# A change to a kernel

A Trainium2 kernel in raw Bass. Each change is traced through the code before it is run; then its result is given, and at the end why.

## The inputs

From the reference program:

~~~python
kernel_name = 'mk_flamingo_gated_d1_seqx_r4_ab3ac4'
~~~

The reference program's inputs, by name, type and shape:

~~~text
x: float32 [4, 512, 512]
ctx_2048: float32 [4, 512, 512]
g_xattn: float32 [1]
g_ffn: float32 [1]
L0_ffn_Wg: float32 [512, 8]
L0_ffn_w1: float32 [8, 512, 2048]
L0_ffn_w2: float32 [8, 2048, 512]
~~~

## The kernel

This version passes the check below. Parts that the changes do not touch are left out, as marked.

~~~python
from contextlib import ExitStack
import concourse.bass as bass
from concourse import mybir
F32 = mybir.dt.float32
F16 = mybir.dt.float16
I32 = mybir.dt.int32
ALU = mybir.AluOpType
ACT = mybir.ActivationFunctionType
X = mybir.AxisListType.X
P = 128
B, T, D = 4, 512, 512
E, F = 8, 2048
S = B * T
C = 640
MT = T // P
NT = S // P
KD = D // P
NF = F // P
NS = C // P
WIDE = 512
FULL = WIDE // P
REST = C - WIDE
EPS = 1e-5
FP8_MAX = 448.0
ACT_EPS, W_EPS = 1e-4, 1e-6
EXPONENT = 0x7F800000
TOP_MANTISSA = 0x00400000
SNAP = 2.0 ** 20
SNAP_MIN = 1.5 * 2.0 ** 14
W_TOP = 32.0
W_LEAST = 2.0 ** -100
GATE_SCALE = 2.0 ** 14
SKIP = 4096.0
def need(eng, sem, value):
    if not isinstance(value, int) or value > 0:
        eng.wait_ge(sem, value)
def alone(eng, sem):
    eng.sem_inc(sem, 1)
class Chain:
    def __init__(self, eng, sem, base, steps):
        self.eng, self.sem, self.base, self.steps, self.n = eng, sem, base, steps, 0
    def step(self, ins):
        ins.then_inc(self.sem, 1)
        self.n += 1
        self.eng.wait_ge(self.sem, self.base + self.n)
    def end(self):
        assert self.n == self.steps, (self.n, self.steps)
def build(nc, x, ctx_in, g_xattn, g_ffn, wg, w1, w2, out, xsplit):
    with ExitStack() as stack:
        def sb(name, shape, dt):
            return stack.enter_context(nc.sbuf_tensor(name, shape, dt))
        def ps(name, shape, dt):
            return stack.enter_context(nc.psum_tensor(name, shape, dt))
        def sem(name):
            return stack.enter_context(nc.semaphore(name))
# ... lines 56 to 65 left out
        w1_split = sb("w1_split", [P, 2, KD, F], F16)
        KB = 256
        region = sb("region", [P, 102 * KB], F32)
        def cut(start_kib, kib, dt=F32):
            piece = region[:, start_kib * KB:(start_kib + kib) * KB]
            return piece if dt == F32 else piece.bitcast(dt)
        w2_split = cut(0, 32, F16).rearrange("p (h f d) -> p h f d", h=2, f=NF)
        hidden = cut(32, 40, F16).rearrange("p (h f c) -> p h f c", h=2, f=NF)
        xT = cut(72, 10, F16).rearrange("p (j c) -> p j c", j=2 * KD)
        x_slots = cut(82, 10, F16).rearrange("p (s c) -> p s c", s=NS)
        acc = cut(92, 10).rearrange("p (s d) -> p s d", s=NS)
# ... lines 77 to 89 left out
        ident16 = sb("ident16", [P, P], F16)
        before = sb("before", [P, P], F16)
        ones16 = sb("ones16", [P, P], F16)
# ... lines 93 to 120 left out
        loads = sb("loads", [P, E], I32)
# ... lines 122 to 128 left out
        empty = sb("empty", [P, NS], F32)
        row_next = sb("row_next", [P, NS], I32)
        back_next = sb("back_next", [P, NS], I32)
        back_now = sb("back_now", [P, NS], I32)
        gate_next = sb("gate_next", [P, NS], F32)
        gate_now = sb("gate_now", [P, NS], F32)
        top1 = sb("top1", [P, NF], F32)
        top2 = sb("top2", [P, KD], F32)
        peak = sb("peak", [P, 2], F32)
        peak_all = sb("peak_all", [P, 2], F32)
        unit = sb("unit", [P, 2], F32)
        w_scale = sb("w_scale", [P, 2], F32)
        w_unscale = sb("w_unscale", [P, 2], F32)
        above = cut(32, 4).rearrange("p (i e f) -> p i e f", i=NT, e=E)
        equal = cut(36, 4).rearrange("p (i e f) -> p i e f", i=NT, e=E)
        mm1 = [ps(f"mm1_{i}", [P, 2, 512], F32) for i in range(2)]
        mm2 = [ps(f"mm2_{i}", [P, D], F32) for i in range(2)]
        marks_ps = ps("marks_ps", [P, 512], F32)
        xT_ps = ps("xT_ps", [P, 2 * KD, P], F16)
        def products(f):
            return mm1[f % 2][:, :, :].rearrange("p c h -> p (c h)")[:, 0:C]
        turn = [mm1[k // 2][:, k % 2, :] for k in range(KD)]
        prod = [mm2[0][:, :], mm2[1][:, :], xT_ps[:, :, :].rearrange("p j t -> p (j t)").bitcast(F32), marks_ps[:, :]]
        xT_banks = [xT_ps, mm2[0][:, :].bitcast(F16).rearrange("p (j t) -> p j t", j=2 * KD)]
        gates_ps = turn[0][0:E, :]
        logit_ps = turn[1][:, 0:MT * E].rearrange("p (m e) -> p m e", m=MT)
        within_ps = marks_ps[:, 0:NT * E].rearrange("p (i e) -> p i e", i=NT)
# ... lines 156 to 159 left out
        x_up_ready x_upped c_up_ready c_upped x_rounded ln1 var1 std1_ready centred ctop ctop_all xq_ready cq_ready xT_turned cT_turned xqT_ready
        cqT_ready prod_done prod_read ln2 var2 std2_ready norm_scale xn_ready xn_hi split_ready
        xnT_turned xnT_ready gates_done gates_kept logits_done logits_read route exp_in exp_out chosen_ready counts_done loads_ready
        pool_passed dve_passed pe_passed picked onehot_ready found_done found_read idx_ready
        peak1_in peak1_out peak2_in peak2_out scale1_ready scale2_ready scaling
        peaked now_ready w1_hi w1_lo w2_hi w2_lo mm1_done hidden_hi hidden_done mm2_done combined
        turned_slots xT_ready""".split()
        q = {n: sem(n) for n in names}
        w1_in = [q[f"w1_in{k}"] for k in range(KD)]
        w2_in = [q[f"w2_in{k}"] for k in range(KD)]
        x_got = [sem(f"x_got{s}") for s in range(NS)]
        acc_got = [sem(f"acc_got{s}") for s in range(NS)]
        rows_back = [sem(f"rows_back{s}") for s in range(NS)]
        LN1_STEPS, LN1_HEAD, LN2_STEPS = 19, 2, 7
        FIND_STEPS, SCALE_STEPS = 3, 3
        WF = NF // KD
        block = stack.enter_context(nc.Block())
        @block.sync
        def _(sp):
            sp.dma_start(x_all[:, 0:MT, :], x_t[:, 0:MT, :]).then_inc(q["x_first"], 16)
            sp.dma_start(cq.rearrange("p (m d) -> p m d", m=MT), ctx_t[0]).then_inc(q["ctx_landed"], 16)
            sp.dma_start(x_all[:, MT:NT, :], x_t[:, MT:NT, :]).then_inc(q["x_rest"], 16)
            def load_w1(e, after):
                for k in range(KD):
                    if after is not None:
                        sp.wait_ge(q["w1_lo"], after + k + 1)
                    sp.dma_start(w1_stage[:, k, :], w1_t[e, :, k, :]).then_inc(w1_in[k], 16)
            def load_w2(e, after):
                for k in range(KD):
                    if after is not None:
                        sp.wait_ge(q["w2_lo"], after + WF * (k + 1))
                    sp.dma_start(w2_stage[:, WF * k:WF * (k + 1), :],
                                 w2_t[e, :, WF * k:WF * (k + 1), :]).then_inc(w2_in[k], 16)
            def load_context(b):
                sp.wait_ge(q["cT_turned"], b * KD)
                sp.dma_start(cq.rearrange("p (m d) -> p m d", m=MT), ctx_t[b]).then_inc(q["ctx_landed"], 16)
            def store(b):
                sp.wait_ge(q["split_ready"], b + 1)
                sp.dma_start(out_t[b], x_all[:, bass.ds(b * MT, MT), :]).then_inc(q["rows_out"], 16)
                sp.dma_start(xsplit_t[b], xn_split.rearrange("p m h d -> p m (h d)")).then_inc(q["split_out"], 16)
                sp.wait_ge(q["split_out"], 16 * b + 16)
                sp.sem_inc(q["split_free"], 1)
            sp.sem_inc(q["split_free"], 1)
            load_context(1)
            load_w1(0, None)
            load_w2(0, None)
            with nc.sync.Fori(1, B - 1) as b:
                load_context(b + 1)
                store(b - 1)
            store(B - 2)
            store(B - 1)
            sp.wait_ge(x_got[NS - 1], 16)
            with nc.sync.Fori(0, E - 1) as e:
                load_w1(e + 1, e * KD)
                load_w2(e + 1, e * NF)
        @block.gpsimd
        def _(pool):
# ... lines 217 to 234 left out
            def context_peaks(b):
                pool.wait_ge(q["ctop"], b + 1)
                alone(pool, q["pool_passed"])
                nc.gpsimd.partition_all_reduce(c_all[:, :], c_top[:, :], P,
                                               bass.bass_isa.ReduceOp.max).then_inc(q["ctop_all"], 1)
            def low_rows(b):
                pool.wait_ge(q["xn_hi"], b + 1)
                alone(pool, q["pool_passed"])
                nc.gpsimd.tensor_tensor(xn_split[:, :, 1, :], xn[:, :, :], xn_split[:, :, 0, :],
                                        ALU.subtract).then_inc(q["split_ready"], 1)
            def context_up(b):
                pool.wait_ge(q["c_up_ready"], b + 1)
                alone(pool, q["pool_passed"])
                parts = cq.rearrange("p (j d) -> p j d", d=P)
                nc.gpsimd.tensor_tensor(parts, parts, c_up[:, :].unsqueeze(2).broadcast_to([P, MT * KD, P]),
                                        ALU.mult).then_inc(q["c_upped"], 1)
            for b in range(2):
                context_peaks(b)
# ... lines 253 to 257 left out
            def weight_peak(j, n):
                pool.wait_ge(q[f"peak{j + 1}_in"], n + 1)
                alone(pool, q["pool_passed"])
                nc.gpsimd.partition_all_reduce(peak_all[:, j:j + 1], peak[:, j:j + 1], P,
                                               bass.bass_isa.ReduceOp.max).then_inc(q[f"peak{j + 1}_out"], 1)
            def gather_x(n):
                pool.wait_ge(q["idx_ready"], n + 1)
                alone(pool, q["pool_passed"])
                for s in range(NS):
                    pool.indirect_dma_start(
                        x_slots[:, s, :], None, xsplit,
                        bass.IndirectOffsetOnAxis(ap=row_next[:, s:s + 1], axis=0)).then_inc(x_got[s], 16)
            def gather_acc():
                for s in range(NS):
                    pool.indirect_dma_start(
                        acc[:, s, :], None, out_rows,
                        bass.IndirectOffsetOnAxis(ap=row_next[:, s:s + 1], axis=0)).then_inc(acc_got[s], 16)
            def scatter(e, s):
                pool.wait_ge(q["combined"], e * NS + s + 2)
                alone(pool, q["pool_passed"])
                pool.indirect_dma_start(
                    out_rows, bass.IndirectOffsetOnAxis(ap=back_now[:, s:s + 1], axis=0), acc[:, s, :], None,
                    bounds_check=S - 1, oob_is_err=False).then_inc(rows_back[s], 16)
            low_rows(B - 2)
            weight_peak(0, 0)
            low_rows(B - 1)
            weight_peak(1, 0)
            pool.wait_ge(q["rows_out"], 16 * B)
            pool.wait_ge(q["split_out"], 16 * B)
            gather_x(0)
            gather_acc()
            with nc.gpsimd.Fori(0, E - 1) as e:
                weight_peak(0, e + 1)
                gather_x(e + 1)
                for s in range(KD - 1):
                    scatter(e, s)
                weight_peak(1, e + 1)
                for s in range(KD - 1, NS):
                    scatter(e, s)
                for s in range(NS):
                    pool.wait_ge(rows_back[s], 16 * e + 16)
                    alone(pool, q["pool_passed"])
                gather_acc()
            for s in range(NS):
                scatter(E - 1, s)
            for s in range(NS):
                pool.wait_ge(rows_back[s], 16 * E)
        @block.tensor
        def _(pe):
            def turn_inputs(b):
                pe.wait_ge(q["cq_ready"], b + 1)
                for k in range(KD):
                    for m in range(MT):
                        mm = pe.transpose(turn[k][:, m * P:(m + 1) * P], cq[:, (m * KD + k) * P:(m * KD + k + 1) * P],
                                          ident32[:, :])
                    mm.then_inc(q["cT_turned"], 1)
                pe.wait_ge(q["xq_ready"], b + 1)
                for k in range(KD):
                    pe.wait_ge(q["cqT_ready"], b * KD + k + 1)
                    for m in range(MT):
                        mm = pe.transpose(turn[k][:, m * P:(m + 1) * P], xq[:, (m * KD + k) * P:(m * KD + k + 1) * P],
                                          ident32[:, :])
                    mm.then_inc(q["xT_turned"], 1)
                pe.wait_ge(q["xqT_ready"], b * KD + KD)
            def attend(b):
                for m in range(MT):
                    need(pe, q["prod_read"], (b - 1) * MT + m + 1)
                    for k in range(KD):
                        mm = pe.matmul(prod[m], xqT[:, k, m * P:(m + 1) * P], cqT[:, k, :],
                                       start=(k == 0), stop=(k == KD - 1))
                    mm.then_inc(q["prod_done"], 1)
            def turn_logits(b):
                pe.wait_ge(q["gates_kept"], b + 1)
                alone(pe, q["pe_passed"])
                for m in range(MT):
                    mm = pe.transpose(logit_ps[:, m, :], gates[:, m * P:(m + 1) * P], ident32[0:E, 0:E])
                mm.then_inc(q["logits_done"], 1)
            def router(b, first=False):
                pe.wait_ge(q["xn_ready"], b + 1)
                for k in range(KD):
                    for m in range(MT):
                        mm = pe.transpose(turn[k][:, m * P:(m + 1) * P], xn[:, m, k * P:(k + 1) * P], ident32[:, :])
                    mm.then_inc(q["xnT_turned"], 1)
                pe.wait_ge(q["xnT_ready"], b * KD + KD)
                if not first:
                    turn_logits(b - 1)
                for k in range(KD):
                    mm = pe.matmul(gates_ps, wg_sb[:, k, :], xnT[:, k, :], start=(k == 0), stop=(k == KD - 1))
                mm.then_inc(q["gates_done"], 1)
            pe.wait_ge(q["consts"], 1)
            def logits_taken(b):
                pe.wait_ge(q["gates_kept"], b + 1)
                pe.wait_ge(q["logits_read"], b + 1)
# ... lines 351 to 367 left out
            pe.matmul(marks_ps[:, 0:NT * E], before[:, :], flat, start=True, stop=True)
            pe.matmul(mm1[0][:, 0, 0:NT * E], ones16[:, :], flat, start=True, stop=True).then_inc(q["counts_done"], 1)
            def find(n, i):
                if i == 0:
                    pe.wait_ge(q["found_read"], n + 1)
                pe.wait_ge(q["onehot_ready"], n * NT + i + 1)
                for s in range(NS):
                    mm = pe.matmul(found_ps[:, s, :], onehot[:, i % 2, s * P:(s + 1) * P], marks_now[:, i, :],
                                   start=(i == 0 and s == 0), stop=(i == NT - 1), skip_group_check=True)
                mm.then_inc(q["found_done"], 1)
            def turn_slots(n, s, into=xT_ps, free=None):
                pe.wait_ge(x_got[s], 16 * n + 16)
                need(pe, q["xT_ready"], n * NS + s if free is None else free)
                for j in range(2 * KD):
                    mm = pe.transpose(into[:, j, :], x_slots[:, s, j * P:(j + 1) * P], ident16[:, :])
                mm.then_inc(q["turned_slots"], 1)
            for i in range(NT):
                find(0, i)
            for s in range(NS):
                turn_slots(0, s, xT_banks[s % 2], s - 1)
            def expert(e, last, rest):
                pe.wait_ge(q["w1_lo"], e * KD + KD)
                pe.wait_ge(q["xT_ready"], e * NS + NS)
                blocks = [(0, WIDE)] + ([(WIDE, rest)] if rest else [])
                for f in range(NF):
                    pe.wait_ge(q["hidden_done"], e * NF + f + 1)
                    cols = slice(f * P, (f + 1) * P)
                    for k in range(KD):
                        for wh, xh in ((0, 0), (0, 1), (1, 0)):
                            for start, size in blocks:
                                mm = pe.matmul(products(f)[:, start:start + size], w1_split[:, wh, k, cols],
                                               xT[:, xh * KD + k, start:start + size],
                                               start=(k == 0 and wh + xh == 0), stop=(k == KD - 1 and wh == 1))
                    mm.then_inc(q["mm1_done"], 1)
                    if not last:
                        find(e + 1, f)
                for s in range(NS if rest else FULL):
                    if s != 1:
                        pe.wait_ge(q["combined"], e * NS + max(s, 1))
                    for f in range(NF):
                        if not last and f % (NF // 2) == 0 and 3 <= 2 * s + f // (NF // 2) < 3 + NS:
                            turn_slots(e + 1, 2 * s + f // (NF // 2) - 3)
                        if s == 0:
                            pe.wait_ge(q["w2_lo"], e * NF + f + 1)
                            pe.wait_ge(q["hidden_done"], e * NF + f + 3)
                        for hh, wh in ((0, 0), (0, 1), (1, 0)):
                            mm = pe.matmul(mm2[s % 2][:, :], hidden[:, hh, f, s * P:(s + 1) * P], w2_split[:, wh, f, :],
                                           start=(f == 0 and hh + wh == 0), stop=(f == NF - 1 and hh == 1))
                    mm.then_inc(q["mm2_done"], 1)
                if not rest:
                    pe.wait_ge(q["combined"], e * NS + FULL)
                    pe.matmul(mm2[FULL % 2][:, 0:E], ident16[:, :], ones16[:, 0:E], start=True,
                              stop=True).then_inc(q["mm2_done"], 1)
            def expert_by_load(e, last):
                load = pe.value_load(loads[0:1, bass.ds(e, 1)], min_val=0, max_val=S)
                with pe.If(load <= WIDE):
                    expert(e, last, 0)
                with pe.Else():
                    with pe.If(load <= WIDE + REST // 2):
                        expert(e, last, REST // 2)
                    with pe.Else():
                        expert(e, last, REST)
            pe.wait_ge(q["loads_ready"], 1)
            with nc.tensor.Fori(0, E - 1) as e:
                expert_by_load(e, False)
            expert_by_load(E - 1, True)
        @block.scalar
        def _(act):
            act.sem_inc(q["logits_read"], 1)
            def x_tile(b, m):
                return x_all[:, bass.ds(b * MT + m, 1), :].rearrange("p o d -> p (o d)")
            def split_w1(n, k):
                act.wait_ge(q["scale1_ready"], n + 1)
                nc.scalar.activation(w1_split[:, 0, k, :], w1_stage[:, k, :], ACT.Copy,
                                     scale=w_scale[:, 0:1]).then_inc(q["w1_hi"], 1)
            def copy_turned(b, turned, done, dst):
                for k in range(KD):
                    act.wait_ge(turned, b * KD + k + 1)
                    nc.scalar.activation(dst[:, k, :], turn[k], ACT.Copy).then_inc(done, 1)
            def centre(b):
                act.wait_ge(q["var1"], b + 1)
                nc.scalar.activation(std[:, :], var_eps[:, :], ACT.Sqrt).then_inc(q["std1_ready"], 1)
                for m in range(MT):
                    last = nc.scalar.activation(xq[:, m * D:(m + 1) * D], x_tile(b, m), ACT.Identity,
                                                bias=neg_mean[:, m:m + 1])
                last.then_inc(q["centred"], 1)
            def normalise(b):
                act.wait_ge(q["var2"], b + 1)
                nc.scalar.activation(std_b[:, :], var_eps2[:, :], ACT.Sqrt).then_inc(q["std2_ready"], 1)
                act.wait_ge(q["norm_scale"], b + 1)
                need(act, q["split_ready"], b)
                for m in range(MT):
                    last = nc.scalar.activation(xn[:, m, :], x_tile(b, m), ACT.Identity, bias=shift[:, m:m + 1],
                                                scale=rstd_b[:, m:m + 1])
                last.then_inc(q["xn_ready"], 1)
            def halve(b):
                act.wait_ge(q["split_free"], b + 1)
                act.wait_ge(q["xn_ready"], b + 1)
                nc.scalar.activation(xn_split[:, :, 0, :], xn[:, :, :], ACT.Copy).then_inc(q["xn_hi"], 1)
            def keep_gates(b):
                act.wait_ge(q["gates_done"], b + 1)
                nc.scalar.activation(gates, gates_ps, ACT.Copy).then_inc(q["gates_kept"], 1)
            def keep_logits(b):
                act.wait_ge(q["logits_done"], b + 1)
                nc.scalar.activation(logits[:, bass.ds(b * MT, MT), :], logit_ps, ACT.Copy).then_inc(q["logits_read"], 1)
            def up(b):
                act.wait_ge(q["x_up_ready"], b + 1)
                for j in range(MT * KD):
                    last = nc.scalar.activation(xq[:, j * P:(j + 1) * P], xq[:, j * P:(j + 1) * P], ACT.Copy,
                                                scale=x_up[:, j // KD, j % KD:j % KD + 1])
                last.then_inc(q["x_upped"], 1)
            def down(b):
                act.wait_ge(q["x_rounded"], b + 1)
                for j in range(MT * KD):
                    last = nc.scalar.activation(xq[:, j * P:(j + 1) * P], xq[:, j * P:(j + 1) * P], ACT.Copy,
                                                scale=x_deq[:, j // KD, j % KD:j % KD + 1])
                last.then_inc(q["xq_ready"], 1)
                copy_turned(b, q["xT_turned"], q["xqT_ready"], xqT)
            centre(0)
            up(0)
            act.wait_ge(q["consts_in"], 48)
            nc.scalar.activation(tanhs[:, :], gains[:, :], ACT.Tanh).then_inc(q["tanh_ready"], 1)
            down(0)
            centre(1)
            def keep(b):
                if b > 0:
                    keep_logits(b - 1)
                keep_gates(b)
# ... lines 496 to 514 left out
            split_w1(0, 1)
            act.wait_ge(q["exp_in"], 1)
            nc.scalar.activation(prob[:, :, :], prob[:, :, :], ACT.Exp).then_inc(q["exp_out"], 1)
            split_w1(0, 2)
            split_w1(0, 3)
            def copy_slots(n, s, bank=xT_ps):
                act.wait_ge(q["turned_slots"], n * NS + s + 1)
                nc.scalar.activation(xT[:, :, s * P:(s + 1) * P], bank[:, :, :], ACT.Copy).then_inc(q["xT_ready"], 1)
            for s in range(NS):
                copy_slots(0, s, xT_banks[s % 2])
            def expert(e, last):
                for f in range(NF):
                    act.wait_ge(q["mm1_done"], e * NF + f + 1)
                    nc.scalar.activation(hidden[:, 0, f, :], products(f), ACT.Relu).then_inc(q["hidden_hi"], 1)
                    if f == 0:
                        act.wait_ge(q["scale2_ready"], e + 1)
                    nc.scalar.activation(w2_split[:, 0, f, :], w2_stage[:, f, :], ACT.Copy,
                                         scale=w_scale[:, 1:2]).then_inc(q["w2_hi"], 1)
                if not last:
                    for s in range(NS):
                        if s < KD:
                            split_w1(e + 1, s)
                        copy_slots(e + 1, s)
            with nc.scalar.Fori(0, E - 1) as e:
                expert(e, False)
            expert(E - 1, True)
        @block.vector
        def _(dve):
            V = nc.vector
            dve.sem_inc(q["hidden_done"], 2)
            dve.sem_inc(q["combined"], 1)
            dve.sem_inc(q["found_read"], 1)
            def x_tile(b, m):
                return x_all[:, bass.ds(b * MT + m, 1), :].rearrange("p o d -> p (o d)")
            def over(ap, n):
                return ap.unsqueeze(len(ap.shape)).broadcast_to(list(ap.shape) + [n])
            def blocks(ap):
                return ap.rearrange("p (j d) -> p j d", d=P)
            def round_fp8(ch, data, done=None):
                ch.step(V.tensor_scalar(snap.bitcast(I32), data.bitcast(I32), EXPONENT, TOP_MANTISSA,
                                        ALU.bitwise_and, ALU.bitwise_or))
                ch.step(V.tensor_scalar(snap, snap, SNAP, SNAP_MIN, ALU.mult, ALU.max))
                ch.step(V.tensor_tensor(data, data, snap, ALU.add))
                last = V.tensor_tensor(data, data, snap, ALU.subtract)
                if done is None:
                    ch.step(last)
                else:
                    last.then_inc(done, 1)
            def refine(ch, var, start, work, result):
                ch.step(V.reciprocal(work, start))
                ch.step(V.tensor_tensor(work, var, work, ALU.mult))
                ch.step(V.tensor_tensor(work, start, work, ALU.add))
                ch.step(V.reciprocal(work, work))
                ch.step(V.tensor_scalar(result, work, 2.0, None, ALU.mult))
            def context_top(b):
                dve.wait_ge(q["ctx_landed"], 16 * b + 16)
                V.tensor_reduce(c_top[:, :], blocks(cq), X, ALU.max, apply_absolute_value=True).then_inc(q["ctop"], 1)
            def statistics(b, landed):
                ch = Chain(dve, q["ln1"], b * LN1_STEPS, LN1_HEAD)
# ... lines 574 to 581 left out
                V.tensor_scalar(neg_mean[:, :], mv[:, :, 0], -1.0, None, ALU.mult)
                V.tensor_scalar(var_eps[:, :], mv[:, :, 1], EPS, None, ALU.add).then_inc(q["var1"], 1)
                ch.end()
            def quantise(b):
# ... lines 586 to 609 left out
            def scale_context(b):
                for k in range(KD):
                    dve.wait_ge(q["cT_turned"], b * KD + k + 1)
                    V.tensor_tensor(blocks(cqT[:, k, :]), blocks(turn[k]), over(c_deq[:, :, k], P),
                                    ALU.mult).then_inc(q["cqT_ready"], 1)
# ... lines 615 to 637 left out
            def w_peak(n, j):
                parts = (top1, top2)[j]
                V.tensor_reduce(peak[:, j:j + 1], parts[:, :], X, ALU.max).then_inc(q[f"peak{j + 1}_in"], 1)
            def w_scales(n, j, steps):
                ch = Chain(dve, q["scaling"], steps, SCALE_STEPS)
                dve.wait_ge(q[f"peak{j + 1}_out"], n + 1)
                u = unit[:, j:j + 1]
                ch.step(V.tensor_scalar(u, peak_all[:, j:j + 1], W_LEAST, None, ALU.max))
                ch.step(V.tensor_scalar(u.bitcast(I32), u.bitcast(I32), EXPONENT, None, ALU.bitwise_and))
                V.tensor_scalar(w_unscale[:, j:j + 1], u, 1.0 / W_TOP, None, ALU.mult)
                ch.step(V.reciprocal(w_scale[:, j:j + 1], u))
                V.tensor_scalar(w_scale[:, j:j + 1], w_scale[:, j:j + 1], W_TOP, None,
                                ALU.mult).then_inc(q[f"scale{j + 1}_ready"], 1)
                ch.end()
            def peak_w1(n, i):
                if i % (NF // KD) == 0:
                    dve.wait_ge(w1_in[i // (NF // KD)], 16 * n + 16)
                part = w1_stage[:, i // (NF // KD), :].rearrange("p (j f) -> p j f", j=NF // KD)[:, i % (NF // KD), :]
                return V.tensor_reduce(top1[:, i:i + 1], part, X, ALU.max, apply_absolute_value=True)
            def peak_w2(n, k):
                dve.wait_ge(w2_in[k], 16 * n + 16)
                return V.tensor_reduce(top2[:, k:k + 1], w2_stage[:, WF * k:WF * (k + 1), :].rearrange(
                    "p f d -> p (f d)"), X, ALU.max, apply_absolute_value=True)
            def low_w1(n, k):
                dve.wait_ge(q["w1_hi"], n * KD + k + 1)
                V.scalar_tensor_tensor(w1_split[:, 1, k, :], w1_stage[:, k, :], w_scale[:, 0:1], w1_split[:, 0, k, :],
                                       ALU.mult, ALU.subtract).then_inc(q["w1_lo"], 1)
# ... lines 665 to 694 left out
            ch.step(V.tensor_reduce(row_a[:, :], logits[:, :, :], X, ALU.max))
            V.tensor_tensor(prob[:, :, :], logits[:, :, :], over(row_a[:, :], E), ALU.subtract).then_inc(q["exp_in"], 1)
            mine = over(logits[:, :, :], E)
            other = logits[:, :, :].unsqueeze(2).broadcast_to([P, NT, E, E])
# ... lines 699 to 712 left out
            step = 1
            while step < NT:
                V.tensor_copy(dst[:, 0:step, :], src[:, 0:step, :])
                ch.step(V.tensor_tensor(dst[:, step:NT, :], src[:, step:NT, :], src[:, 0:NT - step, :], ALU.add))
                src, dst, step = dst, src, 2 * step
            V.tensor_copy(loads[:, :], src[:, NT - 1, :]).then_inc(q["loads_ready"], 1)
            ch.step(V.tensor_tensor(dst[:, :, :], src[:, :, :], total_ps, ALU.subtract))
            ch.step(V.tensor_tensor(pos[:, :, :], dst[:, :, :], within_ps, ALU.add))
            ch.step(V.tensor_scalar(count_a[:, :, :], pos[:, :, :], float(C), None, ALU.is_lt))
            ch.step(V.tensor_tensor(chosen[:, :, :], chosen[:, :, :], count_a[:, :, :], ALU.mult))
            ch.step(V.scalar_tensor_tensor(pos[:, :, :], pos[:, :, :], 1.0, chosen[:, :, :], ALU.add, ALU.mult))
            V.tensor_scalar(slots[:, :, :].rearrange("p e i -> p i e"), pos[:, :, :], -1.0, None, ALU.add)
            ch.step(V.scalar_tensor_tensor(prob[:, :, :], prob[:, :, :], GATE_SCALE, chosen[:, :, :],
# ... lines 726 to 730 left out
            def pick(n, steps):
                V.tensor_copy(slot_now[:, :], slots[:, bass.ds(n, 1), :].rearrange("p o i -> p (o i)"))
                V.tensor_copy(marks_now[:, :, :].rearrange("p i c -> p (i c)"),
                              marks[:, bass.ds(n, 1), :, :].rearrange("p o i c -> p (o i c)")).then_inc(q["picked"], 1)
                dve.wait_ge(q["picked"], steps)
            def onehot_tile(n, i, free):
                if free is not None:
                    dve.wait_ge(q["found_done"], free)
                V.tensor_scalar(onehot[:, i % 2, :], slot_iota[:, :], slot_now[:, i:i + 1], None,
                                ALU.is_equal).then_inc(q["onehot_ready"], 1)
            def read_list(n):
                ch = Chain(dve, q["ln1"], B * LN1_STEPS + n * FIND_STEPS, FIND_STEPS)
                dve.wait_ge(q["found_done"], n * NT + NT)
                V.tensor_copy(found[:, :, :], found_ps).then_inc(q["found_read"], 1)
                dve.wait_ge(q["found_read"], n + 2)
                V.tensor_scalar(empty[:, :], found[:, :, 0], 0.0, SKIP, ALU.is_equal, ALU.mult)
                ch.step(V.tensor_scalar(row_next[:, :], found[:, :, 0], -1.0, 0.0, ALU.add, ALU.max))
                ch.step(V.tensor_tensor(gate_next[:, :], found[:, :, 1], found[:, :, 2], ALU.add))
                V.scalar_tensor_tensor(back_next[:, :], found[:, :, 0], -1.0, empty[:, :], ALU.add, ALU.add)
                ch.step(V.tensor_scalar(gate_next[:, :], gate_next[:, :], tanhs[:, 1:2], None, ALU.mult))
                V.tensor_scalar(gate_next[:, :], gate_next[:, :], 1.0 / GATE_SCALE, None,
                                ALU.mult).then_inc(q["idx_ready"], 1)
                ch.end()
            pick(0, 3)
# ... lines 755 to 762 left out
            def expert(e, last):
                n = e + 1
                if not last:
                    pick(n, e + 4)
                    onehot_tile(n, 0, n * NT - 1)
                for f in range(NF):
                    if not last and f + 1 < NT:
                        onehot_tile(n, f + 1, n * NT + f)
                    dve.wait_ge(q["hidden_hi"], e * NF + f + 1)
                    V.scalar_tensor_tensor(hidden[:, 1, f, :], products(f), 0.0, hidden[:, 0, f, :],
                                           ALU.max, ALU.subtract).then_inc(q["hidden_done"], 1)
                    dve.wait_ge(q["w2_hi"], e * NF + f + 1)
                    V.scalar_tensor_tensor(w2_split[:, 1, f, :], w2_stage[:, f, :], w_scale[:, 1:2],
                                           w2_split[:, 0, f, :], ALU.mult, ALU.subtract).then_inc(q["w2_lo"], 1)
                    if not last:
                        ins = peak_w1(n, f)
                        if f == NF - 1:
                            ins.then_inc(q["peaked"], 1)
                            dve.wait_ge(q["peaked"], e * 2 + 1)
                            w_peak(n, 0)
                for s in range(NS):
                    dve.wait_ge(acc_got[s], 16 * e + 16)
                V.tensor_scalar(gate_now[:, :], gate_next[:, :], w_unscale[:, 0:1], w_unscale[:, 1:2],
                                ALU.mult, ALU.mult)
                V.tensor_copy(back_now[:, :], back_next[:, :]).then_inc(q["now_ready"], 1)
                dve.wait_ge(q["now_ready"], e + 1)
                if not last:
                    read_list(n)
                    w_scales(n, 0, (e + 1) * 2 * SCALE_STEPS)
                for s in range(NS):
                    if not last:
                        if s < KD:
                            low_w1(n, s)
                            ins = peak_w2(n, s)
                        if s == KD - 1:
                            ins.then_inc(q["peaked"], 1)
                            dve.wait_ge(q["peaked"], e * 2 + 2)
                            w_peak(n, 1)
                        if s == KD:
                            w_scales(n, 1, (e + 1) * 2 * SCALE_STEPS + SCALE_STEPS)
                    dve.wait_ge(q["mm2_done"], e * NS + s + 1)
                    V.scalar_tensor_tensor(acc[:, s, :], mm2[s % 2][:, :], gate_now[:, s:s + 1], acc[:, s, :],
                                           ALU.mult, ALU.add).then_inc(q["combined"], 1)
            with nc.vector.Fori(0, E - 1) as e:
                expert(e, False)
            expert(E - 1, True)
_INS = ["x", "ctx_2048", "g_xattn", "g_ffn", "L0_ffn_Wg", "L0_ffn_w1", "L0_ffn_w2"]
def kernel(**inputs):
    import numpy as np
# ... lines 812 to 815 left out
    for name in _INS:
        a = np.ascontiguousarray(inputs[name])
        arrays["in_" + name] = a
        args.append(nc.dram_tensor("in_" + name, a.shape, mybir.dt.from_np(a.dtype), kind="ExternalInput").ap())
    args.append(nc.dram_tensor("out_0", (B, T, D), F32, kind="ExternalOutput").ap())
    args.append(nc.dram_tensor("x_split", (S, 2 * D), F16, kind="Internal").ap())
# ... lines 822 to 824 left out
~~~

## The check

Each version is built for the chip and then run in the instruction-level simulator with its race detector on. The run must end, and the outputs must be finite and agree with the reference within bounds. A version can fail by a data race, a semaphore race, a deadlock, NaN or inf, wrong values, a read of memory that it has not written, or a refusal by the build. The simulator fills memory that was never written with NaN and refuses most reads of bytes that still belong to an earlier tile.

## Change 1, to the kernel above

~~~diff
--- before.py
+++ after.py
@@ -20,6 +20,9 @@
 WIDE = 512
 FULL = WIDE // P
 REST = C - WIDE
+PART = 32
+PARTS = REST // PART
+ORDER = [0, 1, FULL, 2, 3]
 EPS = 1e-5
 FP8_MAX = 448.0
 ACT_EPS, W_EPS = 1e-4, 1e-6
@@ -132,6 +135,8 @@
         back_now = sb("back_now", [P, NS], I32)
         gate_next = sb("gate_next", [P, NS], F32)
         gate_now = sb("gate_now", [P, NS], F32)
+        gate_rest = sb("gate_rest", [P, 2], F32)
+        is_small = sb("is_small", [P, E], F32)
         top1 = sb("top1", [P, NF], F32)
         top2 = sb("top2", [P, KD], F32)
         peak = sb("peak", [P, 2], F32)
@@ -146,7 +151,9 @@
         marks_ps = ps("marks_ps", [P, 512], F32)
         xT_ps = ps("xT_ps", [P, 2 * KD, P], F16)
         def products(f):
-            return mm1[f % 2][:, :, :].rearrange("p c h -> p (c h)")[:, 0:C]
+            return mm1[0][:, f % 2, :]
+        rest1 = mm1[1][:, 0, :].rearrange("p (f c) -> p f c", f=NF)
+        rest2 = mm1[1][:, 1, :]
         turn = [mm1[k // 2][:, k % 2, :] for k in range(KD)]
         prod = [mm2[0][:, :], mm2[1][:, :], xT_ps[:, :, :].rearrange("p j t -> p (j t)").bitcast(F32), marks_ps[:, :]]
         xT_banks = [xT_ps, mm2[0][:, :].bitcast(F16).rearrange("p (j t) -> p j t", j=2 * KD)]
@@ -163,7 +170,7 @@
         pool_passed dve_passed pe_passed picked onehot_ready found_done found_read idx_ready
         peak1_in peak1_out peak2_in peak2_out scale1_ready scale2_ready scaling
         peaked now_ready w1_hi w1_lo w2_hi w2_lo mm1_done hidden_hi hidden_done mm2_done combined
-        turned_slots xT_ready""".split()
+        turned_slots xT_ready rest_first rest_more rest_hi rest_lo rest2_done rest2_read rest_sum""".split()
         q = {n: sem(n) for n in names}
         w1_in = [q[f"w1_in{k}"] for k in range(KD)]
         w2_in = [q[f"w2_in{k}"] for k in range(KD)]
@@ -273,7 +280,7 @@
                         acc[:, s, :], None, out_rows,
                         bass.IndirectOffsetOnAxis(ap=row_next[:, s:s + 1], axis=0)).then_inc(acc_got[s], 16)
             def scatter(e, s):
-                pool.wait_ge(q["combined"], e * NS + s + 2)
+                pool.wait_ge(q["combined"], e * NS + ORDER.index(s) + 2)
                 alone(pool, q["pool_passed"])
                 pool.indirect_dma_start(
                     out_rows, bass.IndirectOffsetOnAxis(ap=back_now[:, s:s + 1], axis=0), acc[:, s, :], None,
@@ -289,16 +296,15 @@
             with nc.gpsimd.Fori(0, E - 1) as e:
                 weight_peak(0, e + 1)
                 gather_x(e + 1)
-                for s in range(KD - 1):
-                    scatter(e, s)
+                scatter(e, ORDER[0])
                 weight_peak(1, e + 1)
-                for s in range(KD - 1, NS):
+                for s in ORDER[1:]:
                     scatter(e, s)
                 for s in range(NS):
                     pool.wait_ge(rows_back[s], 16 * e + 16)
                     alone(pool, q["pool_passed"])
                 gather_acc()
-            for s in range(NS):
+            for s in ORDER:
                 scatter(E - 1, s)
             for s in range(NS):
                 pool.wait_ge(rows_back[s], 16 * E)
@@ -385,52 +391,103 @@
                 find(0, i)
             for s in range(NS):
                 turn_slots(0, s, xT_banks[s % 2], s - 1)
-            def expert(e, last, rest):
+            PASSES = ((0, 0), (0, 1), (1, 0))
+            def first_rest(c, step=None):
+                start = WIDE + PART * c
+                for f in range(NF):
+                    for k in range(KD):
+                        for wh, xh in PASSES:
+                            mm = pe.matmul(rest1[:, f, :], w1_split[:, wh, k, f * P:(f + 1) * P],
+                                           xT[:, xh * KD + k, bass.ds(start, PART)],
+                                           start=(k == 0 and wh + xh == 0), stop=(k == KD - 1 and wh == 1))
+                    if step is not None:
+                        step(f)
+                return mm
+            def second(e, s, last, first=0, end=NF, extra=None):
+                if first == 0:
+                    pe.wait_ge(q["combined"], e * NS + (1 if s < 2 else ORDER.index(s - 2) + 2))
+                for f in range(first, end):
+                    if s == 0:
+                        pe.wait_ge(q["w2_lo"], e * NF + f + 1)
+                        pe.wait_ge(q["hidden_done"], e * NF + f + 3)
+                    if not last and s >= 2 and f % 4 == 2:
+                        n = (s - 2) * 4 + f // 4
+                        if n < NS:
+                            turn_slots(e + 1, n)
+                    for hh, wh in PASSES:
+                        mm = pe.matmul(mm2[s % 2][:, :], hidden[:, hh, f, s * P:(s + 1) * P], w2_split[:, wh, f, :],
+                                       start=(f == 0 and hh + wh == 0), stop=(f == NF - 1 and hh == 1))
+                if end == NF:
+                    mm.then_inc(q["mm2_done"], 1)
+            def bump(name):
+                pe.matmul(rest2[:, 0:E], ident16[:, :], ones16[:, 0:E], start=True, stop=True).then_inc(q[name], 1)
+            def no_rest(e, last):
+                pe.wait_ge(q["rest2_read"], e + 1)
+                bump("rest_first")
+                for c in range(1, PARTS):
+                    bump("rest_more")
+                bump("rest2_done")
+                second(e, 1, last)
+            def some_rest(e, last):
+                pe.wait_ge(q["rest_lo"], e * PARTS + 1)
+                def with_second(f):
+                    if f % 2 == 1:
+                        second(e, 1, last, f // 2, f // 2 + 1)
+                first_rest(0, with_second).then_inc(q["rest_first"], 1)
+            def small_rest(e, last):
+                pe.wait_ge(q["rest2_read"], e + 1)
+                for c in range(1, PARTS):
+                    bump("rest_more")
+                second(e, 1, last, NF // 2, NF)
+                pe.wait_ge(q["rest_lo"], e * PARTS + 2)
+                for f in range(0, NF, PARTS):
+                    for hh, wh in PASSES:
+                        for g in range(PARTS):
+                            mm = pe.matmul(rest2[PART * g:PART * (g + 1), :], hidden[:, hh, f + g, WIDE:WIDE + PART],
+                                           w2_split[:, wh, f + g, :], start=(f == 0 and hh + wh == 0),
+                                           stop=(f + PARTS >= NF and hh == 1))
+                mm.then_inc(q["rest2_done"], 1)
+            def large_rest(e, last):
+                with nc.tensor.Fori(1, PARTS) as c:
+                    pe.wait_ge(q["rest_lo"], e * PARTS + c + 1)
+                    first_rest(c).then_inc(q["rest_more"], 1)
+                second(e, 1, last, NF // 2, NF)
+                pe.wait_ge(q["rest2_read"], e + 1)
+                pe.wait_ge(q["rest_lo"], e * PARTS + PARTS + 1)
+                for f in range(NF):
+                    for hh, wh in PASSES:
+                        mm = pe.matmul(rest2, hidden[:, hh, f, WIDE:C], w2_split[:, wh, f, :],
+                                       start=(f == 0 and hh + wh == 0), stop=(f == NF - 1 and hh == 1))
+                mm.then_inc(q["rest2_done"], 1)
+            def expert(e, last):
                 pe.wait_ge(q["w1_lo"], e * KD + KD)
                 pe.wait_ge(q["xT_ready"], e * NS + NS)
-                blocks = [(0, WIDE)] + ([(WIDE, rest)] if rest else [])
                 for f in range(NF):
                     pe.wait_ge(q["hidden_done"], e * NF + f + 1)
-                    cols = slice(f * P, (f + 1) * P)
                     for k in range(KD):
-                        for wh, xh in ((0, 0), (0, 1), (1, 0)):
-                            for start, size in blocks:
-                                mm = pe.matmul(products(f)[:, start:start + size], w1_split[:, wh, k, cols],
-                                               xT[:, xh * KD + k, start:start + size],
-                                               start=(k == 0 and wh + xh == 0), stop=(k == KD - 1 and wh == 1))
+                        for wh, xh in PASSES:
+                            mm = pe.matmul(products(f), w1_split[:, wh, k, f * P:(f + 1) * P], xT[:, xh * KD + k, 0:WIDE],
+                                           start=(k == 0 and wh + xh == 0), stop=(k == KD - 1 and wh == 1))
                     mm.then_inc(q["mm1_done"], 1)
                     if not last:
                         find(e + 1, f)
-                for s in range(NS if rest else FULL):
-                    if s != 1:
-                        pe.wait_ge(q["combined"], e * NS + max(s, 1))
-                    for f in range(NF):
-                        if not last and f % (NF // 2) == 0 and 3 <= 2 * s + f // (NF // 2) < 3 + NS:
-                            turn_slots(e + 1, 2 * s + f // (NF // 2) - 3)
-                        if s == 0:
-                            pe.wait_ge(q["w2_lo"], e * NF + f + 1)
-                            pe.wait_ge(q["hidden_done"], e * NF + f + 3)
-                        for hh, wh in ((0, 0), (0, 1), (1, 0)):
-                            mm = pe.matmul(mm2[s % 2][:, :], hidden[:, hh, f, s * P:(s + 1) * P], w2_split[:, wh, f, :],
-                                           start=(f == 0 and hh + wh == 0), stop=(f == NF - 1 and hh == 1))
-                    mm.then_inc(q["mm2_done"], 1)
-                if not rest:
-                    pe.wait_ge(q["combined"], e * NS + FULL)
-                    pe.matmul(mm2[FULL % 2][:, 0:E], ident16[:, :], ones16[:, 0:E], start=True,
-                              stop=True).then_inc(q["mm2_done"], 1)
-            def expert_by_load(e, last):
-                load = pe.value_load(loads[0:1, bass.ds(e, 1)], min_val=0, max_val=S)
+                    if f == 1:
+                        load = pe.value_load(loads[0:1, bass.ds(e, 1)], min_val=0, max_val=S)
+                second(e, 0, last)
                 with pe.If(load <= WIDE):
-                    expert(e, last, 0)
+                    no_rest(e, last)
                 with pe.Else():
-                    with pe.If(load <= WIDE + REST // 2):
-                        expert(e, last, REST // 2)
+                    some_rest(e, last)
+                    with pe.If(load <= WIDE + PART):
+                        small_rest(e, last)
                     with pe.Else():
-                        expert(e, last, REST)
+                        large_rest(e, last)
+                second(e, 2, last)
+                second(e, 3, last)
             pe.wait_ge(q["loads_ready"], 1)
             with nc.tensor.Fori(0, E - 1) as e:
-                expert_by_load(e, False)
-            expert_by_load(E - 1, True)
+                expert(e, False)
+            expert(E - 1, True)
         @block.scalar
         def _(act):
             act.sem_inc(q["logits_read"], 1)
@@ -525,15 +582,22 @@
             def expert(e, last):
                 for f in range(NF):
                     act.wait_ge(q["mm1_done"], e * NF + f + 1)
-                    nc.scalar.activation(hidden[:, 0, f, :], products(f), ACT.Relu).then_inc(q["hidden_hi"], 1)
+                    nc.scalar.activation(hidden[:, 0, f, 0:WIDE], products(f), ACT.Relu).then_inc(q["hidden_hi"], 1)
                     if f == 0:
                         act.wait_ge(q["scale2_ready"], e + 1)
                     nc.scalar.activation(w2_split[:, 0, f, :], w2_stage[:, f, :], ACT.Copy,
                                          scale=w_scale[:, 1:2]).then_inc(q["w2_hi"], 1)
+                for c in range(PARTS):
+                    if c == 0:
+                        act.wait_ge(q["rest_first"], e + 1)
+                    else:
+                        act.wait_ge(q["rest_more"], e * (PARTS - 1) + c)
+                    nc.scalar.activation(hidden[:, 0, :, WIDE + PART * c:WIDE + PART * (c + 1)], rest1,
+                                         ACT.Relu).then_inc(q["rest_hi"], 1)
                 if not last:
+                    for s in range(KD):
+                        split_w1(e + 1, s)
                     for s in range(NS):
-                        if s < KD:
-                            split_w1(e + 1, s)
                         copy_slots(e + 1, s)
             with nc.scalar.Fori(0, E - 1) as e:
                 expert(e, False)
@@ -544,6 +608,8 @@
             dve.sem_inc(q["hidden_done"], 2)
             dve.sem_inc(q["combined"], 1)
             dve.sem_inc(q["found_read"], 1)
+            dve.sem_inc(q["rest_lo"], 1)
+            dve.sem_inc(q["rest2_read"], 1)
             def x_tile(b, m):
                 return x_all[:, bass.ds(b * MT + m, 1), :].rearrange("p o d -> p (o d)")
             def over(ap, n):
@@ -716,6 +782,7 @@
                 ch.step(V.tensor_tensor(dst[:, step:NT, :], src[:, step:NT, :], src[:, 0:NT - step, :], ALU.add))
                 src, dst, step = dst, src, 2 * step
             V.tensor_copy(loads[:, :], src[:, NT - 1, :]).then_inc(q["loads_ready"], 1)
+            V.tensor_scalar(is_small[:, :], src[:, NT - 1, :], float(WIDE + PART), None, ALU.is_le)
             ch.step(V.tensor_tensor(dst[:, :, :], src[:, :, :], total_ps, ALU.subtract))
             ch.step(V.tensor_tensor(pos[:, :, :], dst[:, :, :], within_ps, ALU.add))
             ch.step(V.tensor_scalar(count_a[:, :, :], pos[:, :, :], float(C), None, ALU.is_lt))
@@ -769,7 +836,7 @@
                     if not last and f + 1 < NT:
                         onehot_tile(n, f + 1, n * NT + f)
                     dve.wait_ge(q["hidden_hi"], e * NF + f + 1)
-                    V.scalar_tensor_tensor(hidden[:, 1, f, :], products(f), 0.0, hidden[:, 0, f, :],
+                    V.scalar_tensor_tensor(hidden[:, 1, f, 0:WIDE], products(f), 0.0, hidden[:, 0, f, 0:WIDE],
                                            ALU.max, ALU.subtract).then_inc(q["hidden_done"], 1)
                     dve.wait_ge(q["w2_hi"], e * NF + f + 1)
                     V.scalar_tensor_tensor(w2_split[:, 1, f, :], w2_stage[:, f, :], w_scale[:, 1:2],
@@ -780,29 +847,63 @@
                             ins.then_inc(q["peaked"], 1)
                             dve.wait_ge(q["peaked"], e * 2 + 1)
                             w_peak(n, 0)
+                def combine(s):
+                    dve.wait_ge(q["mm2_done"], e * FULL + s + 1)
+                    V.scalar_tensor_tensor(acc[:, s, :], mm2[s % 2][:, :], gate_now[:, s:s + 1], acc[:, s, :],
+                                           ALU.mult, ALU.add).then_inc(q["combined"], 1)
+                def low_rest(c):
+                    dve.wait_ge(q["rest_hi"], e * PARTS + c + 1)
+                    piece = slice(WIDE + PART * c, WIDE + PART * (c + 1))
+                    V.scalar_tensor_tensor(hidden[:, 1, :, piece], rest1, 0.0, hidden[:, 0, :, piece],
+                                           ALU.max, ALU.subtract).then_inc(q["rest_lo"], 1)
+                def combine_rest():
+                    dve.wait_ge(q["rest2_done"], e + 1)
+                    ch = Chain(dve, q["rest_sum"], e * PARTS, PARTS)
+                    ch.step(V.scalar_tensor_tensor(acc[:, FULL, :], rest2, gate_rest[:, 1:2], acc[:, FULL, :],
+                                                   ALU.mult, ALU.add))
+                    for g in range(PARTS):
+                        ins = V.scalar_tensor_tensor(acc[0:PART, FULL, :], rest2[PART * g:PART * (g + 1), :],
+                                                     gate_rest[0:PART, 0:1], acc[0:PART, FULL, :], ALU.mult, ALU.add)
+                        if g < PARTS - 1:
+                            ch.step(ins)
+                        else:
+                            ins.then_inc(q["combined"], 1)
+                    ch.end()
+                    dve.wait_ge(q["combined"], e * NS + ORDER.index(FULL) + 2)
+                    alone(dve, q["rest2_read"])
                 for s in range(NS):
                     dve.wait_ge(acc_got[s], 16 * e + 16)
-                V.tensor_scalar(gate_now[:, :], gate_next[:, :], w_unscale[:, 0:1], w_unscale[:, 1:2],
-                                ALU.mult, ALU.mult)
-                V.tensor_copy(back_now[:, :], back_next[:, :]).then_inc(q["now_ready"], 1)
-                dve.wait_ge(q["now_ready"], e + 1)
+                ch = Chain(dve, q["now_ready"], e * 3, 3)
+                V.tensor_copy(back_now[:, :], back_next[:, :])
+                ch.step(V.tensor_scalar(gate_now[:, :], gate_next[:, :], w_unscale[:, 0:1], w_unscale[:, 1:2],
+                                        ALU.mult, ALU.mult))
+                ch.step(V.tensor_tensor(gate_rest[:, 0:1], gate_now[:, FULL:NS], is_small[:, bass.ds(e, 1)], ALU.mult))
+                ch.step(V.tensor_tensor(gate_rest[:, 1:2], gate_now[:, FULL:NS], gate_rest[:, 0:1], ALU.subtract))
+                ch.end()
                 if not last:
                     read_list(n)
                     w_scales(n, 0, (e + 1) * 2 * SCALE_STEPS)
-                for s in range(NS):
-                    if not last:
-                        if s < KD:
-                            low_w1(n, s)
-                            ins = peak_w2(n, s)
-                        if s == KD - 1:
-                            ins.then_inc(q["peaked"], 1)
-                            dve.wait_ge(q["peaked"], e * 2 + 2)
-                            w_peak(n, 1)
-                        if s == KD:
-                            w_scales(n, 1, (e + 1) * 2 * SCALE_STEPS + SCALE_STEPS)
-                    dve.wait_ge(q["mm2_done"], e * NS + s + 1)
-                    V.scalar_tensor_tensor(acc[:, s, :], mm2[s % 2][:, :], gate_now[:, s:s + 1], acc[:, s, :],
-                                           ALU.mult, ALU.add).then_inc(q["combined"], 1)
+                    peak_w2(n, 0)
+                    peak_w2(n, 1)
+                combine(0)
+                for c in range(PARTS):
+                    low_rest(c)
+                if not last:
+                    peak_w2(n, 2)
+                    peak_w2(n, 3).then_inc(q["peaked"], 1)
+                    dve.wait_ge(q["peaked"], e * 2 + 2)
+                    w_peak(n, 1)
+                combine(1)
+                combine_rest()
+                if not last:
+                    low_w1(n, 0)
+                    low_w1(n, 1)
+                combine(2)
+                if not last:
+                    w_scales(n, 1, (e + 1) * 2 * SCALE_STEPS + SCALE_STEPS)
+                    low_w1(n, 2)
+                    low_w1(n, 3)
+                combine(3)
             with nc.vector.Fori(0, E - 1) as e:
                 expert(e, False)
             expert(E - 1, True)
~~~

### Trace

**Step 1, the diff in order.**
- Constants: `PART=32`, `PARTS=4`, `ORDER=[0,1,4,2,3]`.
- SBUF: `gate_rest` [P,2], `is_small` [P,8], 40 bytes per partition.
- PSUM: `products(f)` becomes bank `f%2` of `mm1[0]`; `rest1` and `rest2` are the two banks of `mm1[1]`.
- Seven semaphores are added.
- Pool: scatter threshold and order; `weight_peak(1)` follows the first scatter.
- PE: `first_rest`, `second`, `bump`, three load paths; `value_load` moves to f=1.
- ACT: hidden width 512, a rest loop of four pieces, all `split_w1` before `copy_slots`.
- DVE: `is_small`, `combine`, `low_rest`, `combine_rest`, a `now_ready` chain, reordered peaks and scales.

**Step 2, main first product.** ACT and DVE read bank `f%2` for f; PE waits `hidden_done >= e*16+f+1`. With the seed of 2, f=2 at e=0 waits 3, which is DVE's f=0 finishing bank 0. f=15 waits 16, f=13's read. DVE waits `hidden_hi`, so ACT has left the bank too. The first writes follow `w1_lo`, incremented by DVE after routing, so the old `total_ps` read in that bank is over.

**Step 3, the counters.** `combined`: seed 1, five per expert in the order 0, 1, FULL, 2, 3.
- e=0: `scatter(0)` waits 2, `scatter(1)` 3, `scatter(4)` 4, `scatter(2)` 5, `scatter(3)` 6. Each is the matching combine.
- e=7: the last waits 35+6=41, which is 1+40.
- `second`: s=0 and 1 wait e*5+1, all of the previous expert; s=2 waits e*5+2 (slot 0 read from `mm2[0]`); s=3 waits e*5+3.

`mm2_done` now rises four per expert in order 0..3, and `combine(s)` waits `e*4+s+1`. The removed dummy increment for slot 4 goes with the removed fifth wait.

**Step 4, the rest on PE, large load (above 544).** `rest_lo` is seeded 1 and gains 4 per expert. At e=0, `some_rest` waits 1; c=1 waits 2, `low_rest(0)`; c=3 waits 4, `low_rest(2)`. Each `low_rest` waits `rest_hi`, so both readers of `rest1` are done. ACT waits `rest_more >= e*3+c`: 1, 2, 3, matching trips of `Fori(1, 4)` (the end is exclusive, as expert E-1 is separate). The final product waits e*4+5, all four pieces.

The columns `512+32c` end at 640 for c=3. Each f writes 32 columns of one bank with its own start, one group closed before the next opens, so the clearing of written bits loses nothing; the interleaved `second` group is in `mm2[1]`. It covers f 0..7 at odd f, and the call with 8..16 completes it with one start and one stop.

**Step 5, small load (513..544).** Could four starts in `rest2` clear each other? Outputs are partitions 0-31, 32-63, 64-95, 96-127. The Trainium skill's PSUM page gives the zero region as the bank times the written quadrants, so each start touches only its own. K=128 and M=32 with an output at 32j is column tiling in its TensorE page, which names 96 as an allowed start. f steps by 4 with g 0..3, covering 16 hidden tiles.

PE waits `rest_lo >= e*4+2`, so piece 0 is complete in both halves. ACT may still write columns 544 onward, but PE reads only 512:544, disjoint bytes.

**Step 6, combining the rest.** Chain: one whole-tile step, then g=0,1,2, four steps for `PARTS`; g=3 increments `combined`. For small loads `gate_rest[:,0]` is the gate and column 1 is gate minus gate, zero; for large loads the reverse. DVE takes one PSUM input at partition 32g and an SBUF input at 0. The quadrant rule of the Vector page concerns two SBUF tensor inputs, and the compiler check compares SBUF starts; `acc` and `gate_rest` both start at 0. DVE then waits `combined >= e*5+4`, which its own g=3 meets, and raises `rest2_read`.

**Step 7, unwritten data or NaN in `no_rest`.** `rest1` is not written there. Both banks were filled over 512 columns by the router's transposes into `turn[2]` and `turn[3]`, with normalised x, so reads find finite values. `bump` writes 8 columns of `rest2` after `rest2_read >= e+1`. The gates of absent slots are zero, and `back_next` adds 4096 so the scatter drops them. Stale hidden values reach no kept row.

**Step 8, ACT and DVE on `rest1` together.** In the no and small paths three `bump("rest_more")` come without waiting for `low_rest`. ACT may read `rest1` for c=1 while DVE reads it for c=0. Bytes are only read, so there is no value hazard, but the PSUM page counts reads against reads in one bank and quadrant as a collision on silicon. Nothing printed orders them. Whether the race detector objects to two reads cannot be settled from the lines; a detector of conflicting accesses needs a write. This stays open as a risk.

**Step 9, overwrites.** `split_w1(e+1)` overwrites `w1_split`, which `first_rest` reads. ACT gets there after `rest_more` reaches e*3+3, raised by or after the last `first_rest`; the PE page has matmuls completing in order. `low_w1` waits `w1_hi`. `copy_slots(e+1, s)` waits `turned_slots`, raised for expert e+1 only in `second` s>=2, after every read of `xT`. Slots n are 0..3 at f=2,6,10,14 of s=2 and 4 at s=3: five. Next expert's ACT rest writes wait `rest_first(e+1)`, after PE's old reads. `w_scales(n,0)` still follows the gate chain, which has three steps for three.

**Step 10, a cycle?** DVE: `read_list`, `w_scales(n,0)` (Pool's first item), w2 peaks (SP waits only for `w2_lo` of this expert), `combine(0)`, `low_rest`, `peak2_in`. Pool's `scatter(0)` needs only `combine(0)` before `weight_peak(1)`, so `w_scales(n,1)` is served. PE's large path needs `low_rest`, which needs ACT and `combine(0)` only. `low_w1(n,0)` needs ACT past its rest loop, reached after `rest_more`. PE s=2 needs `combine(0)`. No loop closes.

**Step 11, routing flag.** `is_small` reads `src[:, NT-1, :]`, last written by a waited step; the next step writes `dst`, the other buffer. Its own completion is covered by that `ch.step`. Some routing lines are left out, but the threshold 544 equals PE's test.

**Step 12, weighing.** No certain fault was met. The riskiest new access is the `rest1` rewriting under two readers, closed by `pe.wait_ge(q["rest_lo"], e * PARTS + c + 1)`. The residual risks are the shared reads of step 8 and the builder's view of the 32-column tiles at partition 96. The forecast is a pass.

Verdict before the run: it passes the check (chance of passing: 74 in 100).

### Result

The version failed with a data race.

~~~text
PsumBankConflict: PSUM bank conflict (core 0): Activation READ(mm1_1) and the earlier DVE READ(mm1_1) both use PSUM bank 2, partitions 0-31, and nothing orders them: the earlier instruction is DVE instruction #408 and engine Activation is only synchronized with DVE instructions through #386.
Prior Instruction I-4710 : DVE TensorScalarPtr wait:S[rest_hi]>=R[DVE_tmp_4705] out=[dt.float16@region_set+27136:[[52224, 128], [640, 16], [1, 32]]] in=[dt.float32@mm1_1_set:[[1024, 128], [1, 512]], 0, dt.float16@region_set+16896:[[52224, 128], [640, 16], [1, 32]]] op0=AluOpType.max reverse0=False op1=AluOpType.subtract reverse1=False apply_transpose=False is_tensor_scalar_addr=False is_scalar_tensor_tensor=True is_tensor_tensor_scan=False negate_second_output=False  update:S[rest_lo]++1
Current Instruction I-3691 : ACT Activation wait:S[rest_more]>=R[Activation_tmp_3688] out=[dt.float16@region_set+16928:[[52224, 128], [640, 16], [1, 32]]] in=[dt.float32@mm1_1_set:[[1024, 128], [1, 512]], 0, 1, 0] func=ActivationFunctionType.Relu  update:S[rest_hi]++1
~~~

## Trying a fix

Step 8 found it: I-3691 is ACT's `rest1` read for c=1 and I-4710 is DVE's `low_rest(0)`, on bank 2 of `mm1_1`. ACT must wait for the previous `low_rest`; one wait there covers both `no_rest` and `small_rest`.

~~~diff
--- before.py
+++ after.py
@@ -593,4 +593,5 @@
                     else:
                         act.wait_ge(q["rest_more"], e * (PARTS - 1) + c)
+                        act.wait_ge(q["rest_lo"], e * PARTS + c + 1)
                     nc.scalar.activation(hidden[:, 0, :, WIDE + PART * c:WIDE + PART * (c + 1)], rest1,
                                          ACT.Relu).then_inc(q["rest_hi"], 1)
~~~

With the seed of 1, the count `e * PARTS + c + 1` includes `low_rest(c - 1)`, so the reads alternate. For c=0, `rest_first` already follows DVE's last read through `rest_lo` or `rest2_read`. DVE's `low_rest(c - 1)` needs only earlier ACT pieces and `combine(0)`, so no wait cycle appears. The main risk is a later fault, such as the 32-partition products into `rest2`, that this conflict hid. Chance of passing: 83 in 100.

The patched version passed the check.

The patched version passes, which confirms the missing order between the two readers; it was not run on a chip. The wait cures the fault, and in `large_rest` it repeats an order that PE's `rest_lo` wait already gives. The wait need not stand on ACT: PE could instead wait on `rest_lo` before each `bump("rest_more")`, untested.

## Why change 1 failed

Two engines' unordered reads of one PSUM bank on the same partitions conflict. The message sets this rule for the check; the Trainium skill's PSUM page says that such overlapping reads on a chip raise `PSUM_COLLISION` and mostly return wrong data. Before the change, PE's `hidden_done` wait held back the next product in a bank, and so ACT's next read through `mm1_done`, until DVE had read the last one.

The trace in hindsight. Step 8 had the pair and the collision rule for reads against reads, then left the pair as an open risk with "a detector of conflicting accesses needs a write". The result refutes that. "Bytes are only read, so there is no value hazard" is also false on the chip, where colliding readers mostly get wrong data. In the small path, a wrong DVE read would damage the low half of piece 0, which is used.

Step 12 then named `pe.wait_ge(q["rest_lo"], e * PARTS + c + 1)` as closing the riskiest access. That line does close the rewriting from piece to piece within an expert, which happens only in `large_rest`, but it does not execute in the two bump paths, so the riskiest access was the shared reads of step 8. The counter values in steps 3 and 4 hold, and the build accepted the tiles at partition 96.

To carry over. When two engines use one PSUM bank in the same 32-partition quadrant, check on every branch that their accesses are ordered, especially where a dummy increment replaces the producer that carried the wait; two reads conflict too.
